# A change to a kernel

A Trainium2 kernel in raw Bass. Each change is traced through the code before it is run; then its result is given, and at the end why.

## The inputs

From the reference program:

~~~python
kernel_name = 'mk_metaformer_d2_conv_nchw256_r4_a414dd'
~~~

The reference program's inputs, by name, type and shape:

~~~text
x: float32 [8, 64, 16, 16]
L0_conv_w_off: float32 [27, 64, 3, 3]
L0_conv_b_off: float32 [27]
L0_conv_w: float32 [64, 64, 3, 3]
L0_conv_b: float32 [64]
L0_conv_gamma: float32 [64]
L0_conv_beta: float32 [64]
L0_conv_run_mean: float32 [64]
L0_conv_run_var: float32 [64]
L0_ffn_U_i: float32 [64, 64]
L0_ffn_V_i: float32 [64, 64]
L0_ffn_b_i: float32 [64]
L0_ffn_U_f: float32 [64, 64]
L0_ffn_V_f: float32 [64, 64]
L0_ffn_b_f: float32 [64]
L0_ffn_U_c: float32 [64, 64]
L0_ffn_V_c: float32 [64, 64]
L0_ffn_b_c: float32 [64]
L0_ffn_U_o: float32 [64, 64]
L0_ffn_V_o: float32 [64, 64]
L0_ffn_b_o: float32 [64]
L1_conv_offset_w: float32 [27, 64, 3, 3]
L1_conv_offset_b: float32 [27]
L1_conv_dcn_w: float32 [64, 64, 3, 3]
L1_ffn_router_w: float32 [8, 64]
L1_ffn_w1: float32 [8, 682, 64]
L1_ffn_w2: float32 [8, 64, 682]
L1_ffn_w3: float32 [8, 682, 64]
~~~

## The kernel

This version passes the check below. Parts that the changes do not touch are left out, as marked.

~~~python
from contextlib import ExitStack
import concourse.bass as bass
from concourse import mybir
F32 = mybir.dt.float32
F16 = mybir.dt.float16
I32 = mybir.dt.int32
ALU = mybir.AluOpType
ACT = mybir.ActivationFunctionType
AX = mybir.AxisListType
B, C, H, W = 8, 64, 16, 16
T = H * W
BQ = B // 2
COLS = BQ * T
P = 2 * C
TAPS = 9
OFF = 3 * TAPS
PW = W + 2
PADN = PW * PW
NP = 6
KG = 3
MATS = 2 * TAPS * 2
TG = 4
NG = MATS // TG
LAG = 4
NEXT = LAG - 1
TL = 5
RING = 3
SR = 6
SSCALE = 1024.0
ZTOP = 8
STEPS = H * W
CHUNK = 256
E = 8
HID = 682
FT = HID // 128
REST = HID % 128
PAIRS = E // 2
PT = 2 * FT + 1
PH = PT * 128
# ... lines 40 to 42 left out
PAIRK = 2 * PH // CHUNK + W2B * C // CHUNK
MAX0 = 4
POWER = MAX0 + W13K + W2K
SPLIT = (POWER + 16, POWER + 30 + 2 * PAIRK)
MLAG = 3
MR = 4
KTOP = 14
XSCALE = 256.0
ZSCALE = 2.0 ** (ZTOP - KTOP) / XSCALE
WTOP = 14
HSCALE = 2.0 ** 15 / (2 * C) ** 2
NCH = 4
CH = B * T // NCH
JJ = CH // 128
def build(nc, x, consts, conv_w, conv_b, sample_w, bn, lstm_u, lstm_v, lstm_b, router, w13, w2, out):
    with ExitStack() as ctx:
        def sb(name, shape, dt=F32):
            return ctx.enter_context(nc.sbuf_tensor(name, shape, dt))
        def sem(name):
            return ctx.enter_context(nc.semaphore(name))
        bank = [ctx.enter_context(nc.psum_tensor(f"bank{i}", [P, 512], F32)) for i in range(8)]
        tent_c = sb("tent_c", [P, 2, 2, TAPS, 16])
        ident = sb("ident", [P, P])
# ... lines 66 to 91 left out
        cmax = sb("cmax", [P, 2])
        cpow = sb("cpow", [1, 3, 2])
        csc = sb("csc", [P, 2, 2])
        ores = sb("ores", [P, T])
        lu = sb("lu", [P, 2, 192])
        lv = sb("lv", [C, 192])
        lb = sb("lb", [1, 192])
        ones = sb("ones", [1, 128])
        hr = sb("hr", [C, 2 * W, B])
        scan_io = sb("scan_io", [C, 2 * B * 3 + 8])
        cell = bank[7][0:C, 0:B * 3].rearrange("p (b k) -> p b k", k=3)
        scan_add = scan_io[:, 0:24]
        scan_mul = scan_io[:, 26:50]
        scan_one = scan_io[:, 0:52].rearrange("p (a n) -> p a n", a=2)[:, :, 0:24] \
            .rearrange("p a (b k) -> p a b k", k=3)[:, :, :, 1]
        scan_ig = scan_io[:, 0:56].rearrange("p (a n) -> p a n", a=2)[:, :, 0:24] \
            .rearrange("p a (b k) -> p a b k", k=3)[:, :, :, 0]
        scan_hc = scan_add.rearrange("p (b k) -> p b k", k=3)[:, :, 2]
        tcell = sb("tcell", [C, B])
        tog = sb("tog", [C, B])
        hup = sb("hup", [P, 2, BQ, W])
        rw = sb("rw", [P, 2 * E])
        wmax = sb("wmax", [P, 2])
        wpart = sb("wpart", [P, W13K + W2K])
        wpow = sb("wpow", [1, 3, 2])
        wsc = sb("wsc", [P, 8])
        w13s = sb("w13s", [P, PAIRS, 2 * PH])
        wh = [sb(f"wh{q}", [P, 2 * PH], F16) for q in range(2)]
# ... lines 120 to 123 left out
        def over(t, at, shape, dt=F32):
            n = 1
            for size in shape[1:]:
                n *= size
            flat = t.rearrange("p a b c -> p (a b c)")
            if dt == F16:
                return flat[:, at:at + n // 2].bitcast(F16)
            return flat[:, at:at + n]
        epsc = sb("epsc", [P, 3])
        dev = sb("dev", [P, 16])
# ... lines 134 to 140 left out
            .rearrange("p (u n) -> p u n", u=MR)
        hl = zw[1][:, :, :, :, :].rearrange("p a b c d -> p (a b c d)")[:, 0:MR * 512] \
            .rearrange("p (u n) -> p u n", u=MR)
        gt = xc[:, :].rearrange("p (k g e) -> p k g e", k=8, e=E)
        small = spare[:, 0:128].rearrange("p (k g) -> p k g", k=8)
        g1 = spare[:, 128:256].rearrange("p (j h e) -> p j h e", j=8, h=2)
        ge = spare[:, 256:320].rearrange("p (q j h k) -> p q j h k", q=2, j=8, h=2)
        def place(p, g):
            return (NG * p + g) % SR
        S = {}
        def s(name):
            if name not in S:
                S[name] = sem(name)
            return S[name]
        for l in range(2):
            for n in ("pads", "flat", "taps", "conv_done", "om_sb", "omt_ps", "omt_sb", "z_ps", "z_act",
                      "z_dve", "sig", "tent", "st_ready", "tr_done", "s_high", "s_low", "sz_done",
                      "dist", "far", "tents", "osb", "out_ps", "out_sb", "res"):
                s(f"c{l}_{n}")
        for l in range(4):
            for n in ("mean", "xc", "sq", "var", "sd", "rs", "rb", "rt", "xn"):
                s(f"n{l}_{n}")
        for n in ("ld_const", "ld_mean", "ld_x", "ld_conv", "ld_lstm", "ld_w13", "ld_late", "ld_w2",
                  "zero", "bn_a", "bn_d",
                  "c_max", "c_tr", "c_pow", "c_bc", "c_scale",
                  "w_part", "w_max", "w_tr", "w_pow", "w_bc", "w_scale", "w_fac", "w_high", "w_split", "w_stored", "l_scaled",
                  "l_gi", "l_o", "l_act", "l_oact", "l_c", "l_tc", "l_h", "l_hc", "l_up", "l_res", "l_init",
                  "m_w0", "m_w1", "m_high", "m_scaled", "m_parts", "m_log", "m_max", "m_exp", "m_sm", "m_ge",
                  "m_h", "m_silu", "m_hid", "m_hh", "m_hl", "m_zero", "m_y", "m_acc", "m_sum", "m_tr",
                  "m_out", "st_out"):
            s(n)
        def pixels(t, p0, p1, b4):
            return t[p0:p1, bass.ts(b4, T)]
        block = ctx.enter_context(nc.Block())
        @block.sync
        def _(sp):
# ... lines 177 to 188 left out
            sp.dma_start(lu[:, :, :], lstm_u).then_inc(s("ld_lstm"), 16)
            sp.dma_start(lv[:, :], lstm_v).then_inc(s("ld_lstm"), 16)
            sp.dma_start(lb[:, :], lstm_b).then_inc(s("ld_lstm"), 16)
            sp.dma_start(rw[:, :], router).then_inc(s("ld_late"), 16)
# ... lines 193 to 197 left out
            def parts(q):
                kept = w13s[:, 2 + q, :].bitcast(F16).rearrange("p (k n) -> p k n", k=2)
                kept2 = w2f[:, 2 + q, :, :].rearrange("p a c -> p (a c)").bitcast(F16)
                used2 = w2p[q][:, :, :, :].rearrange("p a k c -> p (a k c)")
                return ((kept[:, 0, :], wh[q][:, :]), (kept[:, 1, :], wl[q][:, :]), (kept2, used2))
            for q in range(2):
                sp.wait_ge(s("w_split"), q + 1)
                for kept, used in parts(q):
                    sp.dma_start(kept, used).then_inc(s("w_stored"), 16)
            for q in range(2):
                sp.wait_ge(s("w_stored"), 96)
                sp.wait_ge(s("m_h"), 2 * NCH * PT * (q + 1))
                sp.wait_ge(s("m_y"), NCH * (q + 1))
                for kept, used in parts(q):
                    sp.dma_start(used, kept).then_inc(s(f"m_w{q}"), 16)
            for q in range(2):
                sp.wait_ge(s("m_out"), q + 1)
# ... lines 215 to 220 left out
        def _(pe):
            def norm(l, ready, middle=None, end=None):
                for wait_sem, v in ready:
                    pe.wait_ge(s(wait_sem), v)
                for j in range(2):
                    nc.tensor.matmul(bank[j][:, :], mean_w[:, :], xs[:, j * 512:j * 512 + 512],
                                     start=True, stop=True).then_inc(s(f"n{l}_mean"), 1)
                for j in range(8):
                    if j % 4 == 0:
                        pe.wait_ge(s(f"n{l}_sq"), j // 4 + 1)
                    mm = nc.tensor.matmul(bank[2][:, 2 * j:2 * j + 2], sq[:, j * 128:j * 128 + 128],
                                          mean_w[:, 0:P:C], start=(j == 0), stop=True, skip_group_check=True)
                mm.then_inc(s(f"n{l}_var"), 1)
                if middle:
                    middle()
                pe.wait_ge(s(f"n{l}_rb"), 1)
                for j in range(8):
                    mm = nc.tensor.transpose(bank[j // 4][:, j % 4 * 128:j % 4 * 128 + 128],
                                             sq[:, j * 128:j * 128 + 128], ident[:, :])
                    if j % 4 == 3:
                        mm.then_inc(s(f"n{l}_rt"), 1)
                if end:
                    end()
# ... lines 244 to 258 left out
                def turn_offsets(m):
                    pe.wait_ge(s(c + "om_sb"), m + 1)
                    for t in range(2):
                        mm = nc.tensor.transpose(bank[0][:, 256 + t * OFF:256 + (t + 1) * OFF],
                                                 om[:, t * 128:t * 128 + 128], ident[0:OFF, 0:OFF])
                    mm.then_inc(s(c + "omt_ps"), 1)
                def taps(m, half):
                    p = m % 2
                    pe.wait_ge(s(c + "flat"), 2 * m + 2)
                    if m + half > 0:
                        pe.wait_ge(s(c + "z_dve"), 4 * m + 2 * half)
                    src = flat[p][:, half * 128:half * 128 + 128]
                    for j, k0, k1 in ((0, 0, TL), (1, TL, TAPS)):
                        for part in range(2):
                            mm = nc.tensor.matmul(bank[1 + j][:, 0:(k1 - k0) * C], src,
                                                  samp[l][:, part, k0 * C:k1 * C],
                                                  start=(part == 0), stop=(part == 1))
                        mm.then_inc(s(c + "z_ps"), 1)
                def turn_weights(m, g):
                    last = TG * g + TG - 1
                    pe.wait_ge(s(c + "st_ready"), 6 * m + last // (2 * KG) + 1)
                    if NG * m + g >= RING:
                        pe.wait_ge(s(c + "s_low"), NG * m + g - RING + 1)
                    for k in range(TG):
                        t, tap, half = (TG * g + k) // 18, (TG * g + k) % 18 // 2, k % 2
                        mm = nc.tensor.transpose(bank[3 + g % RING][:, k * 128:k * 128 + 128],
                                                 st[m % 2][:, t, tap, half * 128:half * 128 + 128], ident[:, :])
                    mm.then_inc(s(c + "tr_done"), 1)
# ... lines 287 to 303 left out
                def turn(i):
                    pe.wait_ge(s(c + "osb"), i + 1)
                    if i > 0:
                        pe.wait_ge(s(c + "out_sb"), i)
                    for t in range(2):
                        for k in range(2):
                            mm = nc.tensor.matmul(bank[7][:, t * 128:t * 128 + 128],
                                                  osb[:, t, k, :, :].rearrange("p h c -> p (h c)"), ident[:, :],
                                                  start=(t == 0 and k == 0), stop=(k == 1), skip_group_check=True)
                    mm.then_inc(s(c + "out_ps"), 1)
# ... lines 314 to 344 left out
            def turn_max():
                pe.wait_ge(s("c_max"), 2)
                for k in range(2):
                    nc.tensor.transpose(bank[3][0:1, k * 128:k * 128 + 128], cmax[:, k:k + 1], ident[:, :])\
                        .then_inc(s("c_tr"), 1)
            def spread():
                pe.wait_ge(s("l_init"), 1)
                pe.wait_ge(s("c_pow"), 3)
                nc.tensor.matmul(bank[3][:, 256:258], ones[:, :], cpow[:, 2, :], start=True, stop=True)\
                    .then_inc(s("c_bc"), 1)
            norm(0, [("ld_x", 32)], turn_max, spread)
            pe.wait_ge(s("ld_conv"), 16 * 5)
            pe.wait_ge(s("n0_xn"), 2)
            conv(0)
            def gates_x(r, k):
                q = r % 2
                gate, part = k // 3, k % 3
                lo = (C, 0, 2 * C)[gate]
                bk, col = (bank[5 + q], 0) if gate == 2 else (bank[3 + q], gate * 128)
                if part == 0:
                    nc.tensor.matmul(bk[0:C, col:col + 128], lb[:, lo:lo + C], ones[:, :],
                                     start=(gate != 1), stop=False, skip_group_check=True)
                else:
                    hf = part - 1
                    rhs = xn[:, :].rearrange("p (b t) -> p b t", b=BQ)[:, :, r * W:r * W + W]
                    nc.tensor.matmul(bk[0:C, col + hf * C:col + hf * C + C], lu[:, hf, lo:lo + C], rhs,
                                     start=False, stop=False, skip_group_check=True)
            def biases():
                pe.wait_ge(s("ld_lstm"), 16 * 3)
                pe.wait_ge(s("l_init"), 3)
                pe.wait_ge(s("l_scaled"), 4)
                for gate in range(3):
                    gates_x(0, 3 * gate)
            norm(1, [("c0_res", BQ)], biases)
            pe.wait_ge(s("n1_xn"), 2)
            def largest_weights():
                pe.wait_ge(s("w_max"), 2)
                for k in range(2):
                    nc.tensor.transpose(bank[0][0:1, k * 128:k * 128 + 128], wmax[:, k:k + 1], ident[:, :])\
                        .then_inc(s("w_tr"), 1)
            def spread_scales():
                pe.wait_ge(s("w_pow"), 3)
                nc.tensor.matmul(bank[1][:, 0:2], ones[:, :], wpow[:, 2, :], start=True, stop=True)\
                    .then_inc(s("w_bc"), 1)
            for k in range(9):
                if k % 3 > 0:
                    gates_x(0, k)
            for n in range(STEPS):
                r, t = n // W, n % W
                pe.wait_ge(s("l_h"), n + 1)
                prev = hr[:, (n - 1) % (2 * W), :]
                both = bank[3 + r % 2][0:C, 0:256].rearrange("p (k b t) -> p k t b", k=2, t=W)
                go = bank[5 + r % 2][0:C, 0:128].rearrange("p (b t) -> p t b", t=W)[:, t, :]
                nc.tensor.matmul(both[:, 0, t, :], lv[:, C:2 * C], prev, start=False, stop=True,
                                 skip_group_check=True)
                nc.tensor.matmul(both[:, 1, t, :], lv[:, 0:C], prev, start=False, stop=True,
                                 skip_group_check=True).then_inc(s("l_gi"), 1)
                nc.tensor.matmul(go, lv[:, 2 * C:3 * C], prev, start=False, stop=True,
                                 skip_group_check=True).then_inc(s("l_o"), 1)
                if n == POWER + 2:
                    largest_weights()
                elif n == POWER + 7:
                    spread_scales()
                if 3 <= t < 12 and r + 1 < H:
                    gates_x(r + 1, t - 3)
            pe.wait_ge(s("ld_late"), 32)
            norm(2, [("l_res", H)])
            pe.wait_ge(s("n2_xn"), 2)
            conv(1)
            norm(3, [("c1_res", BQ)])
            for j in range(8):
                if j % 4 == 0:
                    pe.wait_ge(s("n3_xn"), j // 4 + 1)
                mm = nc.tensor.matmul(bank[6][:, j * 16:j * 16 + 16], xn[:, j * 128:j * 128 + 128], rw[:, :],
                                      start=(j == 0), stop=True, skip_group_check=True)
            mm.then_inc(s("m_log"), 1)
            pe.wait_ge(s("m_parts"), 2)
            U = 2 * NCH * PT
            with pe.Fori(0, PAIRS // 2) as i:
                def first(u):
                    q, ch, k0 = u // (NCH * PT), u // PT % NCH, u % PT * 128
                    tok = slice(ch * CH, ch * CH + CH)
                    if u % (NCH * PT) == 0:
                        pe.wait_ge(s(f"m_w{q}"), 48 * i + 48)
                    pe.wait_ge(s("m_hid"), U * i + u + 1)
                    for k in range(2):
                        col = k * PH + k0
                        bk = bank[2 * k + u % 2]
                        nc.tensor.matmul(bk[:, :], wh[q][:, col:col + 128], xp[:, tok], start=True, stop=False)
                        nc.tensor.matmul(bk[:, :], wl[q][:, col:col + 128], xp[:, tok], start=False, stop=True)\
                            .then_inc(s("m_h"), 1)
                def second(u):
# ... lines 437 to 464 left out
        def _(act):
            act.dma_start(mean_w[:, :], consts[:, 0:P]).then_inc(s("ld_mean"), 16)
            act.dma_start(ident[:, :], consts[:, P:2 * P]).then_inc(s("ld_mean"), 16)
            def norm(l, eps, following):
                nc.scalar.preload_act_table(ACT.Sqrt)
                for j in range(2):
                    col = slice(j * 512, j * 512 + 512)
                    act.wait_ge(s(f"n{l}_xc"), j + 1)
                    nc.scalar.activation(sq[:, col], xc[:, col], ACT.Square).then_inc(s(f"n{l}_sq"), 1)
                act.wait_ge(s(f"n{l}_var"), 1)
                nc.scalar.activation(dev[:, :], bank[2][:, 0:16], ACT.Sqrt, bias=epsc[:, eps:eps + 1])\
                    .then_inc(s(f"n{l}_sd"), 1)
                nc.scalar.preload_act_table(following)
            def conv(l):
                c = f"c{l}_"
                def pads(m):
                    p, b4 = m % 2, m // 2
                    own, other = C * p, C * (1 - p)
                    if m > 1:
                        act.wait_ge(s(c + "conv_done"), m - 1)
                    src = pixels(xn, own, own + C, b4).rearrange("c (y x) -> c y x", x=W)
                    for lo, x0 in ((own, 1), (other, 0)):
                        dst = pad[p][lo:lo + C, :].rearrange("c (y x) -> c y x", x=PW)
                        nc.scalar.copy(dst[:, 1:1 + H, x0:x0 + W], src).then_inc(s(c + "pads"), 1)
                def offsets(m):
                    act.wait_ge(s(c + "conv_done"), m + 1)
                    nc.scalar.activation(om[:, :], bank[0][0:OFF, 0:T], ACT.Identity,
                                         bias=convb[:, l:l + 1]).then_inc(s(c + "om_sb"), 1)
                def turned(m):
                    p = m % 2
                    if m > 1:
                        act.wait_ge(s(c + "tent"), m - 1)
                    act.wait_ge(s(c + "omt_ps"), m + 1)
                    nc.scalar.copy(omt[p][:, :, :].rearrange("p t k -> p (t k)"), bank[0][:, 256:256 + 2 * OFF])\
                        .then_inc(s(c + "omt_sb"), 1)
                    act.wait_ge(s(c + "omt_sb"), m + 1)
                    nc.scalar.activation(sig[p][:, :, :], omt[p][:, :, 2 * TAPS:OFF], ACT.Sigmoid)\
                        .then_inc(s(c + "sig"), 1)
                def tents(m):
                    act.wait_ge(s(c + "dist"), m + 1)
                    nc.scalar.activation(far[:, :, :, :], dist[:, :, :, :], ACT.Abs).then_inc(s(c + "far"), 1)
                    act.wait_ge(s(c + "far"), m + 1)
                    if m > 1:
                        act.wait_ge(s(c + "st_ready"), 6 * (m - 1))
                    nc.scalar.activation(tent[m % 2][:, :, :, :], far[:, :, :, :], ACT.Relu, scale=-1.0,
                                         bias=epsc[:, 2:3]).then_inc(s(c + "tents"), 1)
                def taps(m, half):
                    for j, k0, k1 in ((0, 0, TL), (1, TL, TAPS)):
                        act.wait_ge(s(c + "z_ps"), 4 * m + 2 * half + j + 1)
                        nc.scalar.activation(zw[m % 2][:, half, k0:k1, 0, :],
                                             bank[1 + j][:, 0:(k1 - k0) * C].rearrange("p (k c) -> p k c", c=C),
                                             ACT.Copy, scale=ZSCALE).then_inc(s(c + "z_act"), 1)
                def high(m, g):
                    act.wait_ge(s(c + "tr_done"), NG * m + g + 1)
                    if NG * m + g >= SR:
                        act.wait_ge(s(c + "sz_done"), NG * m + g - SR + 1)
                    nc.scalar.activation(shi[:, place(m % 2, g), :, :].rearrange("p k n -> p (k n)"),
                                         bank[3 + g % RING][:, :], ACT.Copy, scale=SSCALE)\
                        .then_inc(s(c + "s_high"), 1)
                def summed(i):
                    act.wait_ge(s(c + "sz_done"), NG * (2 * i + 2))
                    if i > 0:
                        act.wait_ge(s(c + "out_ps"), i)
                    for p in range(2):
                        ins = nc.scalar.copy(osb[:, :, :, p, :],
                                             bank[6][:, p * 256:p * 256 + 256]
                                             .rearrange("p (t k c) -> p t k c", t=2, k=2))
                    ins.then_inc(s(c + "osb"), 1)
                def result(i):
                    act.wait_ge(s(c + "out_ps"), i + 1)
                    if i > 0:
                        act.wait_ge(s(c + "res"), i)
                    if l == 0:
                        nc.scalar.activation(ores[:, :], bank[7][:, 0:T], ACT.Relu, scale=bnw[:, 0:1],
                                             bias=bnw[:, 4:5]).then_inc(s(c + "out_sb"), 1)
                    else:
                        nc.scalar.activation(ores[:, :], bank[7][:, 0:T], ACT.Copy, scale=csc[:, 1, 1:2])\
                            .then_inc(s(c + "out_sb"), 1)
# ... lines 543 to 584 left out
            conv(0)
            norm(1, 1, ACT.Tanh)
            def high_part(k):
                e, c = (2, 3, 0, 1)[k // PAIRK], k % PAIRK
                q = e % 2
                if k == 0:
                    act.wait_ge(s("w_scale"), 2)
                if k == 2 * PAIRK:
                    act.wait_ge(s("w_stored"), 96)
                if c < 2 * PH // CHUNK:
                    col = slice(c * CHUNK, c * CHUNK + CHUNK)
                    nc.scalar.activation(wh[q][:, col], w13s[:, e, col], ACT.Copy, scale=wsc[:, 0:1])\
                        .then_inc(s("w_high"), 1)
                else:
                    a = (c - 2 * PH // CHUNK) * (CHUNK // C)
                    row = slice(a, a + CHUNK // C)
                    nc.scalar.activation(w2p[q][:, row, 0, :], w2f[:, e, row, :], ACT.Copy, scale=wsc[:, 1:2])\
                        .then_inc(s("w_high"), 1)
            def lift(r, hf):
                if r >= 2:
                    act.wait_ge(s("l_res"), r - 1)
                nc.scalar.activation(hup[C * hf:C * hf + C, r % 2, :, :],
                                     hr[:, r % 2 * W:r % 2 * W + W, BQ * hf:BQ * hf + BQ].rearrange("p t b -> p b t"),
                                     ACT.Copy, scale=0.5).then_inc(s("l_up"), 1)
            act.wait_ge(s("l_init"), 3)
            for n in range(STEPS):
                r, t = n // W, n % W
                both = bank[3 + r % 2][0:C, 0:256].rearrange("p (k b t) -> p k t b", k=2, t=W)[:, :, t, :]
                go = bank[5 + r % 2][0:C, 0:128].rearrange("p (b t) -> p t b", t=W)[:, t, :]
                act.wait_ge(s("l_gi"), n + 1)
                nc.scalar.activation(scan_ig, both, ACT.Tanh).then_inc(s("l_act"), 1)
                act.wait_ge(s("l_o"), n + 1)
                nc.scalar.activation(tog[:, :], go, ACT.Tanh).then_inc(s("l_oact"), 1)
                act.wait_ge(s("l_c"), n + 1)
                nc.scalar.activation(tcell[:, :], cell[:, :, 2], ACT.Tanh, scale=0.5).then_inc(s("l_tc"), 1)
                if r > 0 and 1 <= t <= 2:
                    lift(r - 1, t - 1)
                for part in range(2):
                    if SPLIT[part] <= n < SPLIT[part] + 2 * PAIRK:
                        high_part(2 * PAIRK * part + n - SPLIT[part])
            act.wait_ge(s("l_h"), STEPS + 1)
            for hf in range(2):
                lift(H - 1, hf)
# ... lines 628 to 639 left out
            U = 2 * NCH * PT
            with act.Fori(0, PAIRS // 2) as i:
                def high(u):
                    act.wait_ge(s("m_hid"), U * i + u + 3)
                    nc.scalar.copy(hh[:, u % MR, :], hid[:, u % MR, :]).then_inc(s("m_hh"), 1)
# ... lines 645 to 652 left out
        def _(gp):
# ... lines 654 to 658 left out
            def conv(l):
                c = f"c{l}_"
                def outer(m):
                    p = m % 2
                    gp.wait_ge(s(c + "tents"), m + 1)
                    gp.wait_ge(s(c + "tent"), m + 1)
                    if m > 1:
                        gp.wait_ge(s(c + "tr_done"), NG * (m - 1))
                    for t in range(2):
                        for k in range(0, TAPS, KG):
                            ty = tent[p][:, t, k:k + KG, :].unsqueeze(3).broadcast_to([P, KG, 16, 16])
                            tx = tentx[p][:, t, k:k + KG, :].unsqueeze(2).broadcast_to([P, KG, 16, 16])
                            nc.gpsimd.tensor_tensor(
                                st[p][:, t, k:k + KG, :].rearrange("p k (y x) -> p k y x", x=16), ty, tx, ALU.mult)\
                                .then_inc(s(c + "st_ready"), 1)
                def add(i):
                    gp.wait_ge(s(c + "out_sb"), i + 1)
                    nc.gpsimd.tensor_tensor(pixels(xs, 0, P, i), pixels(xs, 0, P, i), ores[:, :], ALU.add)\
                        .then_inc(s(c + "res"), 1)
                for m in range(B):
                    outer(m)
                    if m % 2 == 1 and m > 1:
                        add((m - 3) // 2)
                add(BQ - 1)
# ... lines 683 to 701 left out
            U = 2 * NCH * PT
# ... lines 703 to 708 left out
        def _(dve):
            def norm(l, first=None, second=None):
                for j in range(2):
                    col = slice(j * 512, j * 512 + 512)
                    dve.wait_ge(s(f"n{l}_mean"), j + 1)
                    nc.vector.tensor_tensor(xc[:, col], xs[:, col], bank[j][:, :], ALU.subtract)\
                        .then_inc(s(f"n{l}_xc"), 1)
                if first:
                    first()
                dve.wait_ge(s(f"n{l}_sd"), 1)
                nc.vector.reciprocal(dev[:, :], dev[:, :]).then_inc(s(f"n{l}_rs"), 1)
                dve.wait_ge(s(f"n{l}_rs"), 1)
                nc.vector.tensor_copy(sq[:, :].rearrange("p (k c) -> p k c", c=C),
                                      dev[:, :].unsqueeze(2).broadcast_to([P, 16, C])).then_inc(s(f"n{l}_rb"), 1)
                if second:
                    second()
                for j in range(2):
                    col = slice(j * 512, j * 512 + 512)
                    dve.wait_ge(s(f"n{l}_rt"), j + 1)
                    nc.vector.tensor_tensor(xn[:, col], xc[:, col], bank[j][:, :], ALU.mult)\
                        .then_inc(s(f"n{l}_xn"), 1)
            def conv(l):
                c = f"c{l}_"
                def flats(m):
                    p, b4 = m % 2, m // 2
                    own, other = C * p, C * (1 - p)
                    if m > 1:
                        dve.wait_ge(s(c + "z_ps"), 4 * (m - 1))
                    whole = pixels(xn, own, own + C, b4)
                    nc.vector.tensor_scalar(flat[p][own:own + C, :], whole, XSCALE, None, ALU.mult)\
                        .then_inc(s(c + "flat"), 1)
                    dve.wait_ge(s(c + "flat"), 2 * m + 1)
                    nc.vector.scalar_tensor_tensor(out=flat[p][other:other + C, :], in0=whole, scalar=XSCALE,
                                                   in1=flat[p][own:own + C, :], op0=ALU.mult, op1=ALU.subtract)\
                        .then_inc(s(c + "flat"), 1)
                def tap_images(m, half):
                    for j, k0, k1 in ((0, 0, TL), (1, TL, TAPS)):
                        dve.wait_ge(s(c + "z_act"), 4 * m + 2 * half + j + 1)
                        nc.vector.scalar_tensor_tensor(
                            out=zw[m % 2][:, half, k0:k1, 1, :],
                            in0=bank[1 + j][:, 0:(k1 - k0) * C].rearrange("p (k c) -> p k c", c=C),
                            scalar=ZSCALE, in1=zw[m % 2][:, half, k0:k1, 0, :],
                            op0=ALU.mult, op1=ALU.subtract).then_inc(s(c + "z_dve"), 1)
                def distances(m):
                    dve.wait_ge(s(c + "omt_sb"), m + 1)
                    if m > 0:
                        dve.wait_ge(s(c + "far"), m)
                    shift = omt[m % 2][:, :, 0:2 * TAPS].unsqueeze(3).broadcast_to([P, 2, 2 * TAPS, 16])
                    nc.vector.tensor_tensor(dist[:, :, :, :], tent_c[:, :, :, :, :].rearrange("p t a k n -> p t (a k) n"),
                                            shift, ALU.add).then_inc(s(c + "dist"), 1)
                def weighted(m):
                    p = m % 2
                    dve.wait_ge(s(c + "tents"), m + 1)
                    dve.wait_ge(s(c + "sig"), m + 1)
                    nc.vector.tensor_tensor(tentx[p][:, :, :, :], tent[p][:, :, TAPS:2 * TAPS, :],
                                            sig[p][:, :, :].unsqueeze(3).broadcast_to([P, 2, TAPS, 16]), ALU.mult)\
                        .then_inc(s(c + "tent"), 1)
                def low(m, g):
                    dve.wait_ge(s(c + "s_high"), NG * m + g + 1)
                    nc.vector.scalar_tensor_tensor(out=slo[:, place(m % 2, g), :, :].rearrange("p k n -> p (k n)"),
                                                   in0=bank[3 + g % RING][:, :], scalar=SSCALE,
                                                   in1=shi[:, place(m % 2, g), :, :].rearrange("p k n -> p (k n)"),
                                                   op0=ALU.mult, op1=ALU.subtract).then_inc(s(c + "s_low"), 1)
# ... lines 772 to 794 left out
            def largest():
                dve.wait_ge(s("ld_conv"), 80)
                dve.wait_ge(s("ld_late"), 32)
                for l in range(2):
                    nc.vector.tensor_reduce(cmax[:, l:l + 1], samw[l][:, :], AX.X,
                                            ALU.max, apply_absolute_value=True).then_inc(s("c_max"), 1)
            def power(name, pw, src, top):
                dve.wait_ge(s(f"{name}_tr"), 2)
                nc.vector.reduce_max(pw[:, 0, :], src[0:1, 0:256].rearrange("p (k n) -> p k n", k=2), AX.X)\
                    .then_inc(s(f"{name}_pow"), 1)
                dve.wait_ge(s(f"{name}_pow"), 1)
                nc.vector.tensor_scalar(pw[:, 1, :], pw[:, 0, :], 2.0 ** -100, 2.0 ** -top, ALU.max, ALU.mult)\
                    .then_inc(s(f"{name}_pow"), 1)
                dve.wait_ge(s(f"{name}_pow"), 2)
                nc.vector.tensor_scalar(pw[:, 2, :].bitcast(I32), pw[:, 1, :].bitcast(I32), 0x7F800000, None,
                                        ALU.bitwise_and).then_inc(s(f"{name}_pow"), 1)
            nc.vector.memset(ones[:, :], 1.0).then_inc(s("l_init"), 1)
            nc.vector.memset(scan_io[:, :], 0.0).then_inc(s("l_init"), 1)
            dve.wait_ge(s("l_init"), 2)
            nc.vector.memset(scan_one, 1.0).then_inc(s("l_init"), 1)
            nc.vector.memset(hr[:, 2 * W - 1, :], 0.0).then_inc(s("l_h"), 1)
            norm(0, largest, lambda: power("c", cpow, bank[3], KTOP))
            dve.wait_ge(s("c_bc"), 1)
            nc.vector.reciprocal(csc[:, :, 0], bank[3][:, 256:258]).then_inc(s("c_scale"), 1)
            nc.vector.tensor_scalar(csc[:, :, 1], bank[3][:, 256:258], 2.0 ** (KTOP - ZTOP) / SSCALE, None,
                                    ALU.mult).then_inc(s("c_scale"), 1)
            def split_taps(l):
                dve.wait_ge(s("c_scale"), 2)
                nc.vector.tensor_scalar(samp[l][:, 0, :], samw[l][:, :], csc[:, l, 0:1], None, ALU.mult)\
                    .then_inc(s(f"c{l}_taps"), 1)
                dve.wait_ge(s(f"c{l}_taps"), 1)
                nc.vector.scalar_tensor_tensor(out=samp[l][:, 1, :], in0=samw[l][:, :], scalar=csc[:, l, 0:1],
                                               in1=samp[l][:, 0, :], op0=ALU.mult, op1=ALU.subtract)\
                    .then_inc(s(f"c{l}_taps"), 1)
            dve.wait_ge(s("bn_a"), 1)
            nc.vector.reciprocal(bnw[:, 1:2], bnw[:, 0:1]).then_inc(s("bn_d"), 1)
            dve.wait_ge(s("bn_d"), 1)
            nc.vector.tensor_tensor(bnw[:, 2:3], bnw[:, 1:2], bnp[:, 0:1], ALU.mult).then_inc(s("bn_d"), 1)
            nc.vector.tensor_tensor(bnw[:, 3:4], bnp[:, 4:5], bnp[:, 2:3], ALU.subtract).then_inc(s("bn_d"), 1)
            dve.wait_ge(s("bn_d"), 3)
            nc.vector.tensor_tensor(bnw[:, 5:6], bnw[:, 3:4], bnw[:, 2:3], ALU.mult).then_inc(s("bn_d"), 1)
            dve.wait_ge(s("bn_d"), 4)
            nc.vector.tensor_tensor(bnw[:, 4:5], bnw[:, 5:6], bnp[:, 1:2], ALU.add).then_inc(s("bn_d"), 1)
            dve.wait_ge(s("c_scale"), 2)
            nc.vector.tensor_tensor(bnw[:, 0:1], bnw[:, 2:3], csc[:, 0, 1:2], ALU.mult).then_inc(s("bn_d"), 1)
            dve.wait_ge(s("ld_const"), 32)
            conv(0)
            norm(1)
            def largest_part(k):
                if k == 0:
                    dve.wait_ge(s("ld_w13"), 16 * 2 * PAIRS)
                    dve.wait_ge(s("ld_w2"), 16 * PAIRS)
                if k < W13K:
                    part = w13s[:, :, :].rearrange("p e n -> p (e n)")[:, k * CHUNK:k * CHUNK + CHUNK]
                else:
                    part = w2f[:, :, :, :].rearrange("p e a c -> p (e a c)")
                    part = part[:, (k - W13K) * CHUNK:(k - W13K) * CHUNK + CHUNK]
                nc.vector.tensor_reduce(wpart[:, k:k + 1], part, AX.X, ALU.max, apply_absolute_value=True)\
                    .then_inc(s("w_part"), 1)
            def scales(k):
                if k < 2:
                    dve.wait_ge(s("w_part"), W13K + W2K)
                    part = wpart[:, 0:W13K] if k == 0 else wpart[:, W13K:W13K + W2K]
                    nc.vector.reduce_max(wmax[:, k:k + 1], part, AX.X).then_inc(s("w_max"), 1)
                elif k == 4:
                    power("w", wpow, bank[0], WTOP)
                elif k == 9:
                    dve.wait_ge(s("w_bc"), 1)
                    nc.vector.tensor_copy(wsc[:, 2:4], bank[1][:, 0:2]).then_inc(s("w_scale"), 1)
                elif k == 10:
                    nc.vector.reciprocal(wsc[:, 0:2], bank[1][:, 0:2]).then_inc(s("w_scale"), 1)
                elif k == 11:
                    dve.wait_ge(s("w_scale"), 2)
                    nc.vector.tensor_scalar(wsc[:, 4:5], wsc[:, 2:3], 1 / XSCALE, None, ALU.mult)\
                        .then_inc(s("w_fac"), 1)
                elif k == 12:
                    nc.vector.tensor_scalar(wsc[:, 5:6], wsc[:, 0:1], HSCALE / XSCALE / 4.0 ** WTOP, None, ALU.mult)\
                        .then_inc(s("w_fac"), 1)
                elif k == 13:
                    nc.vector.scalar_tensor_tensor(out=wsc[:, 6:7], in0=wsc[:, 2:3], scalar=4.0 ** WTOP / HSCALE,
                                                   in1=wsc[:, 2:3], op0=ALU.mult, op1=ALU.mult)\
                        .then_inc(s("w_fac"), 1)
                elif k == 14:
                    dve.wait_ge(s("w_fac"), 3)
                    nc.vector.tensor_tensor(wsc[:, 7:8], wsc[:, 6:7], wsc[:, 3:4], ALU.mult).then_inc(s("w_fac"), 1)
            def low_part(k):
                e, c = (2, 3, 0, 1)[k // PAIRK], k % PAIRK
                q = e % 2
                dve.wait_ge(s("w_high"), k + 1)
                if c < 2 * PH // CHUNK:
                    col = slice(c * CHUNK, c * CHUNK + CHUNK)
                    nc.vector.scalar_tensor_tensor(out=wl[q][:, col], in0=w13s[:, e, col], scalar=wsc[:, 0:1],
                                                   in1=wh[q][:, col], op0=ALU.mult, op1=ALU.subtract)
                else:
                    a = (c - 2 * PH // CHUNK) * (CHUNK // C)
                    row = slice(a, a + CHUNK // C)
                    ins = nc.vector.scalar_tensor_tensor(out=w2p[q][:, row, 1, :], in0=w2f[:, e, row, :],
                                                         scalar=wsc[:, 1:2], in1=w2p[q][:, row, 0, :],
                                                         op0=ALU.mult, op1=ALU.subtract)
                    if c == PAIRK - 1 and k < 2 * PAIRK:
# ... lines 895 to 898 left out
            def residual(r):
                dve.wait_ge(s("l_up"), 2 * (r + 1))
                row = slice(r * W, r * W + W)
                nc.vector.tensor_tensor(xsv[:, :, row], xsv[:, :, row], hup[:, r % 2, :, :], ALU.add)\
                    .then_inc(s("l_res"), 1)
            dve.wait_ge(s("l_init"), 3)
            for n in range(STEPS):
                r, t = n // W, n % W
                if n > 0:
                    dve.wait_ge(s("l_hc"), n)
                dve.wait_ge(s("l_act"), n + 1)
                nc.vector.tensor_tensor_scan(cell[:, :, :].rearrange("p b k -> p (b k)"),
                                             scan_mul, scan_add, 0.0, ALU.mult, ALU.add).then_inc(s("l_c"), 1)
                dve.wait_ge(s("l_oact"), n + 1)
                dve.wait_ge(s("l_tc"), n + 1)
                nc.vector.scalar_tensor_tensor(out=hr[:, n % (2 * W), :], in0=tog[:, :], scalar=1.0, in1=tcell[:, :],
                                               op0=ALU.add, op1=ALU.mult).then_inc(s("l_h"), 1)
                if n < STEPS - 1:
                    dve.wait_ge(s("l_h"), n + 2)
                    nc.vector.scalar_tensor_tensor(out=scan_hc, in0=hr[:, n % (2 * W), :], scalar=0.5,
                                                   in1=cell[:, :, 2], op0=ALU.mult, op1=ALU.mult)\
                        .then_inc(s("l_hc"), 1)
                if r > 0 and t == 4:
                    residual(r - 1)
                if MAX0 <= n < POWER:
                    largest_part(n - MAX0)
                elif POWER <= n < POWER + 15:
                    scales(n - POWER)
                for part in range(2):
# ... lines 928 to 935 left out
            def col(k):
                return gt[:, k, :, :]
            def wide(a):
                return a.unsqueeze(2).broadcast_to([P, 16, E])
            red = [small[:, k, :] for k in range(8)]
            sm = [0]
            def note(ins):
                sm[0] += 1
                ins.then_inc(s("m_sm"), 1)
                dve.wait_ge(s("m_sm"), sm[0])
# ... lines 946 to 977 left out
            U = 2 * NCH * PT
# ... lines 979 to 1009 left out
            for q in range(2):
                half = slice(8 * q, 8 * q + 8)
                nc.vector.tensor_tensor(sq[:, q * 512:q * 512 + 512].rearrange("p (g c) -> p g c", c=C),
                                        parts[:, half, 0, :], parts[:, half, 1, :], ALU.add).then_inc(s("m_sum"), 1)
            for q in range(2):
                dve.wait_ge(s("m_tr"), q + 1)
                nc.vector.tensor_tensor(xs[:, q * 512:q * 512 + 512], xs[:, q * 512:q * 512 + 512],
                                        bank[6 + q][:, :], ALU.add).then_inc(s("m_out"), 1)
def kernel(**inputs):
    import numpy as np
# ... lines 1020 to 1031 left out
    rank = np.tile(E - np.arange(E), (P, 1))
    consts = np.concatenate([mean, np.eye(P), rank, tents], 1).astype(f)
    def halves(t, fill):
        return np.stack([np.concatenate([t, fill], 0), np.concatenate([fill, t], 0)], 1)
    def conv_weights(w, order):
        w = w[order]
        main = np.stack([w[:, :, ky, kx] for ky in range(3) for kx in (0, 2)], 0)
        zero = np.zeros_like(w[:, :, 0, 0])
        side = np.stack([t for ky in range(3) for t in (w[:, :, ky, 1], zero)], 0)
        return halves(main.transpose(2, 0, 1), side.transpose(2, 0, 1))
    def sample_weights(w):
        t = w.transpose(1, 2, 3, 0).reshape(C, TAPS * C)
        return np.concatenate([t, t], 0)
# ... lines 1045 to 1051 left out
    gates = ("c", "i", "o")
# ... lines 1053 to 1077 left out
    dram = {k: nc.dram_tensor(k, v.shape, F32, kind="ExternalInput").ap() for k, v in arrays.items()}
    out = nc.dram_tensor("out", (B, C, H, W), F32, kind="ExternalOutput").ap()
# ... lines 1080 to 1084 left out
~~~

## The check

Each version is built for the chip and then run in the instruction-level simulator with its race detector on. The run must end, and the outputs must be finite and agree with the reference within bounds. A version can fail by a data race, a semaphore race, a deadlock, NaN or inf, wrong values, a read of memory that it has not written, or a refusal by the build. The simulator fills memory that was never written with NaN and refuses most reads of bytes that still belong to an earlier tile.

## Change 1, to the kernel above

~~~diff
--- before.py
+++ after.py
@@ -98,16 +98,12 @@
         lb = sb("lb", [1, 192])
         ones = sb("ones", [1, 128])
         hr = sb("hr", [C, 2 * W, B])
-        scan_io = sb("scan_io", [C, 2 * B * 3 + 8])
-        cell = bank[7][0:C, 0:B * 3].rearrange("p (b k) -> p b k", k=3)
-        scan_add = scan_io[:, 0:24]
-        scan_mul = scan_io[:, 26:50]
-        scan_one = scan_io[:, 0:52].rearrange("p (a n) -> p a n", a=2)[:, :, 0:24] \
-            .rearrange("p a (b k) -> p a b k", k=3)[:, :, :, 1]
-        scan_ig = scan_io[:, 0:56].rearrange("p (a n) -> p a n", a=2)[:, :, 0:24] \
-            .rearrange("p a (b k) -> p a b k", k=3)[:, :, :, 0]
-        scan_hc = scan_add.rearrange("p (b k) -> p b k", k=3)[:, :, 2]
-        tcell = sb("tcell", [C, B])
+        scan_add = sb("scan_add", [C, B, 3])
+        cell = bank[0][0:C, 32:32 + B * 3].rearrange("p (b k) -> p b k", k=3)
+        gates = bank[0][0:C, 0:B * 3]
+        gate_in = gates.rearrange("p (b k) -> p k b", k=3)
+        kept = scan_add[:, :, 2]
+        tcell = bank[0][0:C, 64:64 + B]
         tog = sb("tog", [C, B])
         hup = sb("hup", [P, 2, BQ, W])
         rw = sb("rw", [P, 2 * E])
@@ -147,6 +143,10 @@
         ge = spare[:, 256:320].rearrange("p (q j h k) -> p q j h k", q=2, j=8, h=2)
         def place(p, g):
             return (NG * p + g) % SR
+        def gate_banks(r, t):
+            q = r % 2
+            return [bk[0:C, lo:lo + 128].rearrange("p (b t) -> p t b", t=W)[:, t, :]
+                    for bk, lo in ((bank[3 + q], 0), (bank[5 - 4 * q], 0), (bank[6 + q], 0))]
         S = {}
         def s(name):
             if name not in S:
@@ -164,7 +164,7 @@
                   "zero", "bn_a", "bn_d",
                   "c_max", "c_tr", "c_pow", "c_bc", "c_scale",
                   "w_part", "w_max", "w_tr", "w_pow", "w_bc", "w_scale", "w_fac", "w_high", "w_split", "w_stored", "l_scaled",
-                  "l_gi", "l_o", "l_act", "l_oact", "l_c", "l_tc", "l_h", "l_hc", "l_up", "l_res", "l_init",
+                  "l_i", "l_gi", "l_o", "l_iact", "l_act", "l_oact", "l_c", "l_tc", "l_h", "l_hc", "l_up", "l_res", "l_init", "l_zero",
                   "m_w0", "m_w1", "m_high", "m_scaled", "m_parts", "m_log", "m_max", "m_exp", "m_sm", "m_ge",
                   "m_h", "m_silu", "m_hid", "m_hh", "m_hl", "m_zero", "m_y", "m_acc", "m_sum", "m_tr",
                   "m_out", "st_out"):
@@ -360,10 +360,10 @@
                 q = r % 2
                 gate, part = k // 3, k % 3
                 lo = (C, 0, 2 * C)[gate]
-                bk, col = (bank[5 + q], 0) if gate == 2 else (bank[3 + q], gate * 128)
+                bk, col = ((bank[3 + q], 0), (bank[5 - 4 * q], 0), (bank[6 + q], 0))[gate]
                 if part == 0:
                     nc.tensor.matmul(bk[0:C, col:col + 128], lb[:, lo:lo + C], ones[:, :],
-                                     start=(gate != 1), stop=False, skip_group_check=True)
+                                     start=True, stop=False, skip_group_check=True)
                 else:
                     hf = part - 1
                     rhs = xn[:, :].rearrange("p (b t) -> p b t", b=BQ)[:, :, r * W:r * W + W]
@@ -380,11 +380,11 @@
             def largest_weights():
                 pe.wait_ge(s("w_max"), 2)
                 for k in range(2):
-                    nc.tensor.transpose(bank[0][0:1, k * 128:k * 128 + 128], wmax[:, k:k + 1], ident[:, :])\
+                    nc.tensor.transpose(bank[2][0:1, k * 128:k * 128 + 128], wmax[:, k:k + 1], ident[:, :])\
                         .then_inc(s("w_tr"), 1)
             def spread_scales():
                 pe.wait_ge(s("w_pow"), 3)
-                nc.tensor.matmul(bank[1][:, 0:2], ones[:, :], wpow[:, 2, :], start=True, stop=True)\
+                nc.tensor.matmul(bank[2][:, 256:258], ones[:, :], wpow[:, 2, :], start=True, stop=True)\
                     .then_inc(s("w_bc"), 1)
             for k in range(9):
                 if k % 3 > 0:
@@ -393,11 +393,10 @@
                 r, t = n // W, n % W
                 pe.wait_ge(s("l_h"), n + 1)
                 prev = hr[:, (n - 1) % (2 * W), :]
-                both = bank[3 + r % 2][0:C, 0:256].rearrange("p (k b t) -> p k t b", k=2, t=W)
-                go = bank[5 + r % 2][0:C, 0:128].rearrange("p (b t) -> p t b", t=W)[:, t, :]
-                nc.tensor.matmul(both[:, 0, t, :], lv[:, C:2 * C], prev, start=False, stop=True,
-                                 skip_group_check=True)
-                nc.tensor.matmul(both[:, 1, t, :], lv[:, 0:C], prev, start=False, stop=True,
+                gi, gg, go = gate_banks(r, t)
+                nc.tensor.matmul(gi, lv[:, C:2 * C], prev, start=False, stop=True,
+                                 skip_group_check=True).then_inc(s("l_i"), 1)
+                nc.tensor.matmul(gg, lv[:, 0:C], prev, start=False, stop=True,
                                  skip_group_check=True).then_inc(s("l_gi"), 1)
                 nc.tensor.matmul(go, lv[:, 2 * C:3 * C], prev, start=False, stop=True,
                                  skip_group_check=True).then_inc(s("l_o"), 1)
@@ -606,13 +605,16 @@
                 nc.scalar.activation(hup[C * hf:C * hf + C, r % 2, :, :],
                                      hr[:, r % 2 * W:r % 2 * W + W, BQ * hf:BQ * hf + BQ].rearrange("p t b -> p b t"),
                                      ACT.Copy, scale=0.5).then_inc(s("l_up"), 1)
-            act.wait_ge(s("l_init"), 3)
+            act.wait_ge(s("l_zero"), 1)
             for n in range(STEPS):
                 r, t = n // W, n % W
-                both = bank[3 + r % 2][0:C, 0:256].rearrange("p (k b t) -> p k t b", k=2, t=W)[:, :, t, :]
-                go = bank[5 + r % 2][0:C, 0:128].rearrange("p (b t) -> p t b", t=W)[:, t, :]
+                gi, gg, go = gate_banks(r, t)
+                if n > 0:
+                    act.wait_ge(s("l_hc"), n)
+                act.wait_ge(s("l_i"), n + 1)
+                nc.scalar.activation(gate_in[:, 1, :], gi, ACT.Tanh).then_inc(s("l_iact"), 1)
                 act.wait_ge(s("l_gi"), n + 1)
-                nc.scalar.activation(scan_ig, both, ACT.Tanh).then_inc(s("l_act"), 1)
+                nc.scalar.activation(gate_in[:, 2, :], gg, ACT.Tanh).then_inc(s("l_act"), 1)
                 act.wait_ge(s("l_o"), n + 1)
                 nc.scalar.activation(tog[:, :], go, ACT.Tanh).then_inc(s("l_oact"), 1)
                 act.wait_ge(s("l_c"), n + 1)
@@ -809,9 +811,9 @@
                 nc.vector.tensor_scalar(pw[:, 2, :].bitcast(I32), pw[:, 1, :].bitcast(I32), 0x7F800000, None,
                                         ALU.bitwise_and).then_inc(s(f"{name}_pow"), 1)
             nc.vector.memset(ones[:, :], 1.0).then_inc(s("l_init"), 1)
-            nc.vector.memset(scan_io[:, :], 0.0).then_inc(s("l_init"), 1)
+            nc.vector.memset(scan_add[:, :, :], 1.0).then_inc(s("l_init"), 1)
             dve.wait_ge(s("l_init"), 2)
-            nc.vector.memset(scan_one, 1.0).then_inc(s("l_init"), 1)
+            nc.vector.memset(kept, 0.0).then_inc(s("l_init"), 1)
             nc.vector.memset(hr[:, 2 * W - 1, :], 0.0).then_inc(s("l_h"), 1)
             norm(0, largest, lambda: power("c", cpow, bank[3], KTOP))
             dve.wait_ge(s("c_bc"), 1)
@@ -840,6 +842,8 @@
             dve.wait_ge(s("ld_const"), 32)
             conv(0)
             norm(1)
+            dve.wait_ge(s("n1_xn"), 1)
+            nc.vector.memset(gates, 0.0).then_inc(s("l_zero"), 1)
             def largest_part(k):
                 if k == 0:
                     dve.wait_ge(s("ld_w13"), 16 * 2 * PAIRS)
@@ -857,12 +861,12 @@
                     part = wpart[:, 0:W13K] if k == 0 else wpart[:, W13K:W13K + W2K]
                     nc.vector.reduce_max(wmax[:, k:k + 1], part, AX.X).then_inc(s("w_max"), 1)
                 elif k == 4:
-                    power("w", wpow, bank[0], WTOP)
+                    power("w", wpow, bank[2], WTOP)
                 elif k == 9:
                     dve.wait_ge(s("w_bc"), 1)
-                    nc.vector.tensor_copy(wsc[:, 2:4], bank[1][:, 0:2]).then_inc(s("w_scale"), 1)
+                    nc.vector.tensor_copy(wsc[:, 2:4], bank[2][:, 256:258]).then_inc(s("w_scale"), 1)
                 elif k == 10:
-                    nc.vector.reciprocal(wsc[:, 0:2], bank[1][:, 0:2]).then_inc(s("w_scale"), 1)
+                    nc.vector.reciprocal(wsc[:, 0:2], bank[2][:, 256:258]).then_inc(s("w_scale"), 1)
                 elif k == 11:
                     dve.wait_ge(s("w_scale"), 2)
                     nc.vector.tensor_scalar(wsc[:, 4:5], wsc[:, 2:3], 1 / XSCALE, None, ALU.mult)\
@@ -906,16 +910,17 @@
                 r, t = n // W, n % W
                 if n > 0:
                     dve.wait_ge(s("l_hc"), n)
+                dve.wait_ge(s("l_iact"), n + 1)
                 dve.wait_ge(s("l_act"), n + 1)
                 nc.vector.tensor_tensor_scan(cell[:, :, :].rearrange("p b k -> p (b k)"),
-                                             scan_mul, scan_add, 0.0, ALU.mult, ALU.add).then_inc(s("l_c"), 1)
+                                             gates, scan_add[:, :, :].rearrange("p b k -> p (b k)"), 0.0, ALU.mult, ALU.add).then_inc(s("l_c"), 1)
                 dve.wait_ge(s("l_oact"), n + 1)
                 dve.wait_ge(s("l_tc"), n + 1)
                 nc.vector.scalar_tensor_tensor(out=hr[:, n % (2 * W), :], in0=tog[:, :], scalar=1.0, in1=tcell[:, :],
                                                op0=ALU.add, op1=ALU.mult).then_inc(s("l_h"), 1)
                 if n < STEPS - 1:
                     dve.wait_ge(s("l_h"), n + 2)
-                    nc.vector.scalar_tensor_tensor(out=scan_hc, in0=hr[:, n % (2 * W), :], scalar=0.5,
+                    nc.vector.scalar_tensor_tensor(out=kept, in0=hr[:, n % (2 * W), :], scalar=0.5,
                                                    in1=cell[:, :, 2], op0=ALU.mult, op1=ALU.mult)\
                         .then_inc(s("l_hc"), 1)
                 if r > 0 and t == 4:
~~~

### Trace

1. The hunks in order:
- Hunk 1: `scan_io` and its views go. `scan_add` [64,8,3] is SBUF. `gates` = bank 0 cols 0..23, `cell` = bank 0 cols 32..55, `tcell` = bank 0 cols 64..71. `gate_in` and `kept` are views.
- Hunk 2: `gate_banks(r, t)` gives banks 3,5,6 for even rows and 4,1,7 for odd rows.
- Hunk 3: semaphores `l_i`, `l_iact`, `l_zero` are added.
- Hunks 4-6: `gates_x` targets those banks with `start=True` on every bias; the weight-scale scratch moves from banks 0/1 to bank 2; PE increments `l_i` and `l_gi` separately.
- Hunk 7: ACT waits `l_zero` and `l_hc`, and issues two tanh writes into bank 0.
- Hunks 8-11: DVE memsets change, bank 0 is zeroed after `norm(1)`, `scales` reads bank 2, and the scan takes `gates` and `scan_add`.

2. Arithmetic of the scan. Before: k=0 had mul 0, add tanh(i); k=1 had mul 1, add 1; k=2 had mul tanh(c), add carried cell. The result was (1+tanh i)·tanh c + carry. Now `scan_add` is 1,1,kept and `gates` is 0,tanh(i),tanh(c). State: k=0 gives 0·s+1 = 1; k=1 gives tanh(i)+1; k=2 gives tanh(c)·(1+tanh i)+kept. This is the same value, and the zero at k=0 isolates each batch entry. `gate_in[:, 1, :]` receives `gi` from `lv[:, C:2*C]`, `gate_in[:, 2, :]` receives `gg` from `lv[:, 0:C]`; the bias and input parts use `lo = (C, 0, 2 * C)[gate]`, which matches.

3. Initial contents. `memset(scan_add, 1.0)` increments `l_init` to 2; the wait for 2 precedes `memset(kept, 0.0)`, which brings 3. DVE retains `dve.wait_ge(s("l_init"), 3)` before the loop. PE's `l_init` 1 still refers to `ones`. All 24 columns of `gates` are written by `memset(gates, 0.0)`; `act.wait_ge(s("l_zero"), 1)` orders ACT's first write after it. DVE's first scan is behind `l_iact` and `l_act`, so it is also behind the memset. `cell` is written by the scan before ACT reads it, and `tcell` is written by ACT before DVE reads it. No unwritten byte is met.

4. Does the memset of bank 0 meet `norm(1)` still using that bank? DVE has already waited `n1_rt` 1, given by the fourth transpose, the last into bank 0. Its own read, `xn[:, 0:512]`, is covered by `dve.wait_ge(s("n1_xn"), 1)`. PE writes nothing further in bank 0 until norm 2, because `largest_weights` now uses bank 2. That question is settled.

5. Bank 0 between ACT and DVE. The Trainium skill's PSUM page says two engines on one bank and quadrant collide even at disjoint columns, so every pair matters.
- n=0: ACT writes the i gate after `l_i` 1 and the c gate after `l_gi` 1. DVE scans after `l_iact` 1 and `l_act` 1. Meanwhile ACT reads bank 6 into SBUF `tog`. After `l_c` 1 ACT reads `cell` and writes `tcell`; DVE waits `l_tc` 1, reads `tcell`, gives `l_h` 2, waits for it, reads `cell` into `kept`, gives `l_hc` 1.
- n=1: ACT has `act.wait_ge(s("l_hc"), n)` = 1 before its first write. So the read of `cell` is finished.
- n=100: ACT waits `l_hc` 100, the increment of step 99. Other ACT and DVE work in the loop (`lift`, `high_part`, `low_part`, `residual`, `largest_part`) is in SBUF, and `scales` reads bank 2, not bank 0.
- n=255: no `kept` update; ACT goes on only to SBUF lifts after `l_h` 257.
No overlapping pair remains. The same wait covers `tog` and the overwritten gates.

6. PE against ACT on the gate banks. At n=0 PE writes banks 3, 5, 6 in turn; ACT reads bank 3 after `l_i`, while PE may write 5 or 6, which are different banks. At n=1 PE waits `l_h` 2, whose DVE instruction waited on `l_oact` and `l_tc`; all three gate reads are complete. `gates_x(1, k)` at t=3..11 writes 4, 1, 7 while ACT reads 3, 5, 6. In row 2 the banks return to 3, 5, 6, started at t=3 of row 1 after ACT's row 0 reads. At n=255 banks 4, 1, 7 are last read, before `l_h` 257.

7. Are banks 6, 7 and 1 free when first taken? `biases` runs in `norm(1)`, after `c0_res` 4. That increment follows `out_sb`, which follows `out_ps`, which follows `osb`, written by ACT's read of bank 6 and then bank 7. So both are finished. Bank 1 is first taken at r=0, t=6, after `pe.wait_ge(s("n1_xn"), 2)`. Parts of conv are left out, but these printed semaphores order the printed readers.

8. Accumulation bits. Each gate now owns a bank, so `start=True` on its bias clears no other open group; the bias sets all 128 columns, and the two input halves and recurrent matmuls add. The former exception `start=(gate != 1)` existed for two gates sharing a bank, which no longer occurs.

9. Bank 2 scratch. Transposes go to cols 0..255 after `w_max` 2; DVE's `power` waits `w_tr` 2 and reads `src[0:1, 0:256]`. PE's matmul into 256..257 waits `w_pow` 3, so the reduce is over. DVE reads both after `w_bc` 1. ACT's earlier read in `norm(1)` precedes `n1_sd`, then `n1_rb`, which PE awaited. Norm 2's writes to banks 0, 1, 2 come after `l_res` 16, whose last residual needs `l_up` 32, and the final lifts need `l_h` 257.

10. Operand legality. The scan has one PSUM input and SBUF `scan_add`; the `hr` update has `tog` SBUF and `tcell` PSUM; the `kept` update has `hr` SBUF and `cell` PSUM. Each stays at one PSUM tensor input, and all PSUM writes are F32. SBUF shrinks, and semaphores grow by three to about 147, under the 256 on the core, of which some are reserved.

11. Deadlock and names. ACT step n needs `l_hc` n, from DVE step n-1, which needs only ACT step n-1 and PE step n-1. DVE's `residual` at t=4 needs lifts from t=1 and 2. The chain goes forward. The local `kept` in the sync function shadows only there; `gates` in `kernel` is another function.

12. Forecast: a pass. The riskiest access is ACT's tanh write into bank 0 next to DVE's read of `cell`; `act.wait_ge(s("l_hc"), n)` closes it. Omitted lines are the residual uncertainty.

Verdict before the run: it passes the check (chance of passing: 89 in 100).

### Result

The version passed the check. It also gave the right result on a Trainium2 chip.

## Why change 1 passed

A near version failed with a data race:

~~~text
RaceCondition: Single-core race (core 0)
WRITE(bank0) without proper synchronization with prior op READ(bank0) which is DVE instruction #166, but this WRITE is only synchronized with DVE instructions through #165.
Prior Instruction I-10131 : DVE TensorTensor wait:S[n1_rt]>=1 out=[dt.float32@xn_set:[[1024, 128], [1, 512]]] in=[dt.float32@xc_set:[[1024, 128], [1, 512]], dt.float32@bank0_set:[[512, 128], [1, 512]]] op=AluOpType.mult  update:S[n1_xn]++1
Current Instruction I-10134 : DVE Memset out=[dt.float32@bank0_set:[[512, 64], [1, 24]]] mode=Const constant=0  update:S[l_zero]++1
~~~

From that version to this one:

~~~diff
--- before.py
+++ after.py
@@ -100,9 +100,9 @@
         hr = sb("hr", [C, 2 * W, B])
         scan_add = sb("scan_add", [C, B, 3])
-        cell = bank[7][0:C, 0:B * 3].rearrange("p (b k) -> p b k", k=3)
+        cell = bank[0][0:C, 32:32 + B * 3].rearrange("p (b k) -> p b k", k=3)
         gates = bank[0][0:C, 0:B * 3]
         gate_in = gates.rearrange("p (b k) -> p k b", k=3)
         kept = scan_add[:, :, 2]
-        tcell = bank[7][0:C, 64:64 + B]
+        tcell = bank[0][0:C, 64:64 + B]
         tog = sb("tog", [C, B])
         hup = sb("hup", [P, 2, BQ, W])
@@ -147,5 +147,5 @@
             q = r % 2
             return [bk[0:C, lo:lo + 128].rearrange("p (b t) -> p t b", t=W)[:, t, :]
-                    for bk, lo in ((bank[3 + q], 0), (bank[5 - 4 * q], 0), (bank[6], q * 128))]
+                    for bk, lo in ((bank[3 + q], 0), (bank[5 - 4 * q], 0), (bank[6 + q], 0))]
         S = {}
         def s(name):
@@ -361,5 +361,5 @@
                 gate, part = k // 3, k % 3
                 lo = (C, 0, 2 * C)[gate]
-                bk, col = ((bank[3 + q], 0), (bank[5 - 4 * q], 0), (bank[6], q * 128))[gate]
+                bk, col = ((bank[3 + q], 0), (bank[5 - 4 * q], 0), (bank[6 + q], 0))[gate]
                 if part == 0:
                     nc.tensor.matmul(bk[0:C, col:col + 128], lb[:, lo:lo + C], ones[:, :],
@@ -406,6 +406,4 @@
                     spread_scales()
                 if 3 <= t < 12 and r + 1 < H:
-                    if t >= 9:
-                        pe.wait_ge(s("l_oact"), n + 1)
                     gates_x(r + 1, t - 3)
             pe.wait_ge(s("ld_late"), 32)
@@ -612,4 +610,6 @@
                 r, t = n // W, n % W
                 gi, gg, go = gate_banks(r, t)
+                if n > 0:
+                    act.wait_ge(s("l_hc"), n)
                 act.wait_ge(s("l_i"), n + 1)
                 nc.scalar.activation(gate_in[:, 1, :], gi, ACT.Tanh).then_inc(s("l_iact"), 1)
@@ -843,4 +843,5 @@
             conv(0)
             norm(1)
+            dve.wait_ge(s("n1_xn"), 1)
             nc.vector.memset(gates, 0.0).then_inc(s("l_zero"), 1)
             def largest_part(k):
~~~

The most exposed new write is `nc.vector.memset(gates, 0.0)`. It zeroes bank 0 columns that the first `xn` multiply of `norm(1)` has just read. Both are DVE instructions, with only the second multiply printed between them. The line `dve.wait_ge(s("n1_xn"), 1)` keeps it right: that value is the first multiply's own increment.

The near version lacked this wait. Its message names I-10131, the TensorTensor that reads bank 0 and updates `n1_xn`, and I-10134, the Memset that updates `l_zero`. It says the write is synchronized only through DVE #165, while the read is #166. The rule is therefore the message's: program order on DVE does not clear an earlier read of the same columns of a bank. The Trainium skill's VectorE page likewise says that a DRAIN does not make a same-engine read-after-write safe; it measures no write after a read. The near version on a chip is not run.

The other new risk comes from putting `cell`, `tcell` and `gates` all in bank 0. ACT's gate write of step n could meet DVE's read of `cell` for `kept` in step n-1, and `l_i` alone does not cover it. `act.wait_ge(s("l_hc"), n)` does. The near version had `cell` in bank 7, so its run does not test this wait.

The trace in hindsight. The forecast was right. Step 4 decided it: it closed the memset with the very `n1_xn` wait that the near version lacked. Step 5 closed ACT's bank 0 writes against DVE's read of `cell`, which step 12 ranked riskiest. No step's conclusion is false, but step 7 misplaces one read: `osb` is filled from bank 6 alone, and ACT's read of bank 7 is the one that gives `out_sb`. Recounted: three new semaphores bring the printed names to 147, the last `l_h` wait is 257, and `l_up` reaches 32. Steps 7 and 9 touch partly omitted code; step 7 admits it, and step 9 relies on the last `residual` call, which is not printed. The result settles these doubts for this version in the simulator, and the chip gave the right result in a separate run.

To carry over. When a scratch operand moves onto columns of a PSUM bank that an earlier instruction of the same engine reads, look for a wait or an explicit drain that covers that read before the first write, and repeat the check for every loop step that rewrites those columns.
